# A change to a kernel

A Trainium2 kernel in raw Bass for eight cores. Each change is traced through the code before it is run; then its result is given, and at the end why.

## The inputs

The reference program's inputs, by name, type and shape, before any split over the cores:

~~~text
L0_attn_x: float32 [8, 512, 128]
L0_attn_W_DKV: float32 [128, 32]
L0_attn_W_UK: float32 [32, 128]
L0_attn_W_UV: float32 [32, 128]
L0_attn_W_UQ: float32 [128, 128]
L0_attn_W_O: float32 [128, 128]
L0_ffn_U1: float32 [128, 32]
L0_ffn_V1: float32 [32, 512]
L0_ffn_b1: float32 [512]
L0_ffn_U2: float32 [512, 32]
L0_ffn_V2: float32 [32, 128]
L0_ffn_b2: float32 [128]
L1_attn_W_A: float32 [128, 128]
L1_attn_W_B: float32 [128, 128]
L1_attn_W_C: float32 [128, 128]
L1_ffn_w_gate: int32 [384, 128]
L1_ffn_w_up: int32 [384, 128]
L1_ffn_w_down: int32 [128, 384]
~~~

## The kernel

This version passes the check below. Parts that the changes do not touch are left out, as marked.

~~~python
from contextlib import ExitStack
import numpy as np
import concourse.bass as bass
import concourse.mybir as mybir
F32 = mybir.dt.float32
BF16 = mybir.dt.bfloat16
I32 = mybir.dt.int32
ALU = mybir.AluOpType
ACT = mybir.ActivationFunctionType
AX_X = mybir.AxisListType.X
NCORES = 8
P = 128
SEQ = 512
BLK = SEQ // P
HEADS, HD = 16, 8
HH = HEADS // 2
HPQ = 4
QUADS = HEADS // HPQ
LAT = RANK = 32
FF = 512
FC = FF // P
HID = 384
HC = HID // P
SCALE = 1.0 / HD ** 0.5
PRODUCTS = ((0, 0), (0, 1), (1, 0), (1, 1), (0, 2), (2, 0))
PARTS = 3
MAX_ROW = 64
DIRECT = (0, 3)
MASKED = -1e30
EPS_LN = 1e-5
EPS_NORM = 1e-12
POWER_ITERS = 10
KRYLOV = POWER_ITERS + 2
NORMS = 2 * POWER_ITERS + 1
GAIN = 12.0
DEQUANT = 1.0 / 127.0
LEVELS = (7, 8, 9, 9)
POWERS = max(LEVELS) - 1
PAD = P // 2
LATE = 5
ONES_BF16_PAIR = float(np.array([0x3F803F80], np.uint32).view(np.float32)[0])
C_DKV, C_UKV, C_U1, C_V1, C_END = 0, P, 3 * P, 4 * P, 4 * P + FF
TILES = [(j, h, 1, P * (BLK - j)) for j in (0, 1) for h in range(4)]
TILES += [(2, 0, 2, 2 * P), (2, 2, 2, 2 * P), (3, 0, 4, P)]
NT = len(TILES)
NTILES = NT * QUADS
P_OFF = [0]
for _j in range(BLK):
    P_OFF.append(P_OFF[-1] + HPQ * P * (BLK - _j))
S1_ORDER = (10, 0, 1, 4, 5, 8, 2, 3, 6, 7, 9)
S2_ORDER = ((0, 1, 4, 5, 8, 2, 3, 6, 7, 9, 10),) + (QUADS - 1) * (tuple(range(NT)),)
S1_TILES_OF_PAIR = (6, 11)
NEGATIONS = ((0, 0), (0, 1), (1, 0), (2, 0), (3, 0), (3, 1))
WARM_START, WARM_FOLD, WARM_ROWS, WARM_ROWS_2 = 5, 1, 6, 2
MISC = [("spectral", 1), ("spectral", 2), ("spectral", 3), ("spectral", 4), ("spectral", 5), ("max_t", 0, 0),
        ("max_t", 0, 1), ("max_t", 1, 0), ("spectral", 6), ("max_t", 2, 0), ("ctx_t", 0), ("max_t", 3, 0),
        ("max_t", 3, 1), ("ctx_t", 1), ("spectral", 7), ("ctx_t", 2), ("power", 0), ("power", 1), ("power", 2),
        ("power", 3), ("power", 4), ("power", 5), ("power", 6), ("power", 7)]
def misc_filled(*what):
    return sum(use[0] != "power" for use in MISC[:MISC.index(what) + 1])
def misc_freed(*what):
    return sum(use[0] != "power" and not (use[0] == "max_t" and use[1] in DIRECT) for use in MISC[:MISC.index(what) + 1])
def last_max(n):
    return ("max_t", n, 1 if n in DIRECT else 0)
def s1_tile_of(k):
    n, p = divmod(k, NT)
    return (n,) + TILES[S1_ORDER[p]]
def s2_tile_of(k):
    n, p = divmod(k, NT)
    return (n,) + TILES[S2_ORDER[n][p]]
def exps_of_block(n, j):
    return NT * n + 1 + max(p for p, t in enumerate(S2_ORDER[n]) if TILES[t][0] == j)
def freed_before(k):
    return max(0, k - 2)
def build_program():
    nc = bass.Bass("TRN2", target_bir_lowering=False)
    def inp(name, shape, dt=F32):
        return nc.dram_tensor(name, shape, dt, kind="ExternalInput").ap()
    xT_in = inp("xT_in", [P, SEQ])
    wq_in = inp("wq_in", [P, P])
    w32_in = inp("w32_in", [LAT, C_END])
    wabc_in = inp("wabc_in", [P, 6, P])
    wo_in = inp("wo_in", [P, P])
    b1_in = inp("b1_in", [P, FC])
    u2_in = inp("u2_in", [P, FC, RANK])
    v2_in = inp("v2_in", [P, P])
    b2_in = inp("b2_in", [P, 1])
    wi_in = inp("wi_in", [P, 3 * HC, P], I32)
    out = nc.dram_tensor("out", [P, BLK, P], F32, kind="ExternalOutput").ap()
    with ExitStack() as ctx:
        def sb(name, shape, dt=F32):
            return ctx.enter_context(nc.sbuf_tensor(name, shape, dt))
        def sem(name):
            return ctx.enter_context(nc.semaphore(name))
        bank_s1 = ctx.enter_context(nc.psum_tensor("bank_s1", [P, 3, 512], F32))
        bank_s2 = ctx.enter_context(nc.psum_tensor("bank_s2", [P, 3, 512], F32))
        bank_ctx = ctx.enter_context(nc.psum_tensor("bank_ctx", [P, 512], F32))
        misc = ctx.enter_context(nc.psum_tensor("bank_misc", [P, 512], F32))
# ... lines 99 to 148 left out
        nrm = sb("nrm", [3, NORMS])
        scales = sb("scales", [3, NORMS])
        sig = sb("sig", [3, 4])
        dsig = sb("dsig", [3, 3])
        rsig = sb("rsig", [P, 3])
        wn = sb("wn", [P, 4, P])
        pw = sb("pw", [P, POWERS, 2, P])
        xn = sb("xn", [P, 4, BLK, P])
        x_t = sb("x_t", [P, 3, BLK, P])
        x_b = sb("x_b", [P, BLK, P])
        stats = sb("stats", [P, 4, BLK, 6])
        mv = sb("mv", [P, 4, BLK, 2])
        var_eps = sb("var_eps", [P, 4, BLK])
        rstd = sb("rstd", [P, 4, BLK])
        hid = sb("hid", [P, BLK, FC, P])
        low_rank = sb("low_rank", [P, BLK, P])
        h_sb = sb("h_sb", [P, max(LEVELS) + 1, PAD + SEQ])
        sil = sb("sil", [P, BLK, HC, P])
        hid2 = sb("hid2", [P, BLK, HC, P])
        scratch = sb("scratch", [P, 2])
        s_x = sem("x_transposed_loaded")
        s_wq = sem("query_weights_loaded")
        s_w32 = sem("low_rank_weights_loaded")
        s_w32b = sem("mlp_weights_loaded")
        s_wabc = sem("recurrence_weights_loaded")
        s_late = sem("late_inputs_loaded")
        s_const = sem("pool_constants_set")
        s_causalT = sem("transposed_mask_set")
        s_zero = sem("score_operands_preset")
        s_vset = sem("vector_constants_set")
        s_fold = sem("weights_folded")
        s_folded = sem("folds_copied")
        s_qkv = sem("queries_keys_values_done")
        s_hi = sem("high_parts_ready")
        s_mid = sem("middle_parts_ready")
        s_low = sem("low_parts_ready")
        s_rest = sem("rests_ready")
        s_v = sem("values_copied")
        s_rows = [sem(f"score_rows_of_half_{half}_placed") for half in range(2)]
        s_rows_pool = [sem(f"score_rows_of_half_{half}_placed_by_pool") for half in range(2)]
        s_pad = sem("state_padding_zeroed")
        s_wi = sem("integer_weights_loaded")
        s_wf = sem("integer_weights_scaled")
        s_sp = sem("spectral_steps_done")
        s_se = sem("spectral_steps_copied")
        s_sa = sem("spectral_squares_copied")
        s_warm = sem("warm_operand_set")
        s_dv = sem("spectral_vector_ops")
        s_mo = sem("spectral_products_ready")
        s_po = sem("spectral_pool_ops")
        s_sig = sem("inverse_sigmas_ready")
        s_wn = sem("matrices_normalised")
        s_pwd = sem("powers_done")
        s_pw = sem("powers_copied")
        s_mf = sem("misc_filled")
        s_mr = sem("misc_freed")
        s_s1 = sem("s1_tiles_done")
        s_max = sem("s1_tiles_reduced")
        s_nhi = sem("negated_max_high_ready")
        s_nm = sem("negated_max_ready")
        s_mdma = sem("max_rows_placed")
        s_mhead = [sem(f"max_rows_of_head_{h}_placed") for h in range(HPQ)]
        s_s2 = sem("s2_tiles_done")
        s_exp = sem("exp_tiles_done")
        s_msk = sem("prob_blocks_masked")
        s_pv = sem("pv_quads_done")
        s_cx = sem("contexts_copied")
        s_rs = sem("row_sums_inverted")
        s_lct = sem("last_context_halves_transposed")
        s_cn = sem("last_context_halves_normalised")
        s_ct = sem("context_halves_transposed_back")
        s_ctc = sem("context_halves_copied")
        s_y = [sem(f"branch_{k}_done") for k in range(4)]
        s_stats = [sem(f"norm_{k}_stats_ready") for k in range(4)]
        s_aggr = [sem(f"norm_{k}_moments_ready") for k in range(4)]
        s_eps = [sem(f"norm_{k}_variances_ready") for k in range(4)]
        s_root = [sem(f"norm_{k}_inverse_deviations_ready") for k in range(4)]
        s_norm = [sem(f"norm_{k}_done") for k in range(4)]
# ... lines 227 to 231 left out
        s_lr = sem("low_rank_done")
        s_lrc = sem("low_rank_copied")
        s_in = sem("recurrence_inputs_done")
        s_level = [sem(f"tile_{q}_levels_done") for q in range(4)]
        s_state = [sem(f"tile_{q}_states_ready") for q in range(4)]
        s_gate = sem("gate_done")
        s_up = sem("up_done")
        s_sil = sem("silu_done")
        s_hid2 = sem("hidden2_ready")
        s_out = sem("output_written")
        def rows_of_product(t, half):
            a, b = PRODUCTS[t][0], PARTS + PRODUCTS[t][1]
            return (qk_all[t * HD:(t + 1) * HD, half * HH:(half + 1) * HH, :, :],
                    parts[half * HH * HD:(half + 1) * HH * HD, a:b + 1:b - a, :])
        def direct_rows(h):
            return misc_bf[32 * h:32 * h + 2, 0:SEQ]
        def score_tile(bank, k, heads, cols):
            return bank[:, k % 3, 0:heads * cols].rearrange("p (h c) -> p h c", h=heads)
        B = [bank_s1[:, n, :] for n in range(3)] + [bank_s2[:, n, :] for n in range(3)] + [bank_ctx[:, :], misc[:, :]]
        LAST_CTX, CTX_BACK = (B[0], B[5]), (B[0], B[5])
        BRANCH = ((B[1], B[2], B[3], B[4]),) + 3 * ((B[3], B[4], B[3], B[4]),)
        TRANSPOSED = (B[5], B[6])
        HIDDEN, LOW_RANK, POWER = (B[0], B[1]), B[2], B[7]
        STATE = (B[0], B[1], B[2], B[7])
        GATE, UP = (B[0], B[2]), (B[1], B[7])
        def state(level, q, back=0):
            first = PAD + q * P - back
            return h_sb[:, level, first:first + P]
        block = ctx.enter_context(nc.Block())
        @block.sync
        def _(sp):
            sp.dma_start(w32[:, 0:C_U1], w32_in[:, 0:C_U1]).then_inc(s_w32, 16)
            sp.dma_start(wq[:, :], wq_in).then_inc(s_wq, 16)
            sp.dma_start(w32[:, C_U1:C_END], w32_in[:, C_U1:C_END]).then_inc(s_w32b, 16)
            sp.wait_ge(s_zero, 2)
            for t, ready, count in ((0, s_hi, 2), (2, s_mid, 1), (1, s_mid, 2), (4, s_low, 2)):
                sp.wait_ge(ready, count)
                dst, src = rows_of_product(t, 0)
                sp.dma_start(dst, src).then_inc(s_rows[0], 16)
            for t in (0, 2, 1, 5, 4):
                dst, src = rows_of_product(t, 1)
                sp.dma_start(dst, src).then_inc(s_rows[1], 16)
            sp.dma_start(wi[:, :, :], wi_in).then_inc(s_wi, 16)
            sp.dma_start(wo[:, :], wo_in).then_inc(s_late, 16)
            sp.dma_start(u2[:, :, :], u2_in).then_inc(s_late, 16)
            sp.dma_start(v2[:, :], v2_in).then_inc(s_late, 16)
            sp.dma_start(b1[:, :], b1_in).then_inc(s_late, 16)
            sp.dma_start(b2[:, :], b2_in).then_inc(s_late, 16)
            for n in range(QUADS):
                if n not in DIRECT:
                    sp.wait_ge(s_mr, misc_freed("max_t", n, 0))
                    sp.dma_start(q_all[MAX_ROW:MAX_ROW + 2, HPQ * n:HPQ * n + HPQ, :], max_rows[:, :]).then_inc(s_mdma, 16)
            for i in range(BLK):
                sp.wait_ge(s_norm[3], i + 1)
                sp.dma_start(out[:, i, :], xn[:, 3, i, :]).then_inc(s_out, 16)
            sp.wait_ge(s_out, 16 * BLK)
        @block.gpsimd
        def _(pool):
            nc.gpsimd.memset(ones[:, :], 1.0).then_inc(s_const, 1)
            nc.gpsimd.memset(causal[:, :], 0.0).then_inc(s_const, 1)
            nc.gpsimd.memset(causalT[:, :], 0.0).then_inc(s_causalT, 1)
            nc.gpsimd.affine_select(out=ident[:, :], in_=ones[:, :], compare_op=ALU.is_equal, fill=0.0, base=0,
                                    pattern=[[1, P]], channel_multiplier=-1)._wait_ge(s_const, 2).then_inc(s_const, 1)
            nc.gpsimd.affine_select(out=causal[:, :], in_=causal[:, :], compare_op=ALU.is_ge, fill=MASKED, base=0,
                                    pattern=[[-1, P]], channel_multiplier=1).then_inc(s_const, 1)
            nc.gpsimd.memset(qk_f32[:, :, 1, :], ONES_BF16_PAIR).then_inc(s_zero, 1)
            nc.gpsimd.tensor_copy(ident_bf[:, :], ident[:, :])._wait_ge(s_const, 3).then_inc(s_const, 1)
            nc.gpsimd.memset(pick[:, :, :], 0.0).then_inc(s_const, 1)
            pool.wait_ge(s_const, 6)
            for i in range(3):
                nc.gpsimd.memset(pick[:, i, i:i + 1], 1.0).then_inc(s_const, 1)
            nc.gpsimd.memset(minus_half[:, :], -0.5).then_inc(s_const, 1)
            nc.gpsimd.memset(halves[:, :], 0.5).then_inc(s_const, 1)
            nc.gpsimd.affine_select(out=causalT[:, :], in_=causalT[:, :], compare_op=ALU.is_ge, fill=MASKED, base=0,
                                    pattern=[[1, P]], channel_multiplier=-1)._wait_ge(s_causalT, 1).then_inc(s_causalT, 1)
            pool.wait_ge(s_zero, 2)
            pool.wait_ge(s_mid, 2)
            for half in range(2):
                dst, src = rows_of_product(3, half)
                pool.dma_start(dst, src).then_inc(s_rows_pool[half], 16)
            nc.gpsimd.memset(h_sb[:, :, 0:PAD], 0.0).then_inc(s_pad, 1)
            pool.wait_ge(s_se, 2)
            nc.gpsimd.tensor_tensor(root_gain[:, :], gain[:, :], halves[:, 0:1], ALU.pow)._wait_ge(s_const, 11).then_inc(s_po, 1)
            nc.gpsimd.tensor_scalar(eps_scaled[:, :], root_gain[:, :], EPS_NORM, None, ALU.mult)._wait_ge(s_po, 1).then_inc(s_po, 1)
            def odd_products():
                nc.gpsimd.tensor_tensor(moments_sb[:, :, 0:NORMS:2], us[:, :, 0:KRYLOV - 1], us[:, :, 1:KRYLOV], ALU.mult)._wait_ge(s_mr, misc_freed("spectral", 5)).then_inc(s_mo, 1)
            def even_products():
                nc.gpsimd.tensor_tensor(moments_sb[:, :, 1:NORMS:2], us[:, :, 1:KRYLOV - 1], us[:, :, 1:KRYLOV - 1], ALU.mult)._wait_ge(s_mr, misc_freed("spectral", 5)).then_inc(s_mo, 1)
            def roots():
                nc.gpsimd.tensor_tensor(nrm[:, :], nsq[:, :], halves[:, :], ALU.pow)._wait_ge(s_mr, misc_freed("spectral", 6)).then_inc(s_po, 1)
            def scale(k):
                before = ones[0:3, 0:1] if k == 0 else scales[:, k - 1:k]
                nc.gpsimd.tensor_scalar(scales[:, k:k + 1], before, eps_scaled[:, :], nrm[:, k:k + 1],
                                        ALU.mult, ALU.add)._wait_ge(s_po, k + 3).then_inc(s_po, 1)
            def sigma(step):
                if step == 0:
                    nc.gpsimd.tensor_tensor(sig[:, 0:1], scales[:, NORMS - 2:NORMS - 1], scales[:, NORMS - 1:NORMS],
                                            ALU.mult)._wait_ge(s_po, NORMS + 3).then_inc(s_sig, 1)
                elif step == 1:
                    nc.gpsimd.tensor_scalar(sig[:, 2:3], sig[:, 0:1], sig[:, 1:2], root_gain[:, :], ALU.mult, ALU.mult)._wait_ge(s_sig, 2).then_inc(s_sig, 1)
                else:
                    nc.gpsimd.tensor_scalar(dsig[:, :], ident[0:3, 0:3], sig[:, 2:3], None, ALU.mult)._wait_ge(s_sig, 3).then_inc(s_sig, 1)
            def mask(n, j):
                blk = probs[:, n % 2, P_OFF[j]:P_OFF[j + 1]].rearrange("p (h c) -> p h c", h=HPQ)[:, :, 0:P]
                nc.gpsimd.affine_select(out=blk, in_=blk, compare_op=ALU.is_ge, fill=0.0, base=0,
                                        pattern=[[0, HPQ], [1, P]], channel_multiplier=-1)._wait_ge(s_exp, exps_of_block(n, j)).then_inc(s_msk, 1)
            def dequant(c):
                nc.gpsimd.tensor_scalar(wf[:, c, :], wi[:, c, :], DEQUANT, None, ALU.mult)._wait_ge(s_wi, 16).then_inc(s_wf, 1)
            def root(stage, i):
                nc.gpsimd.tensor_tensor(rstd[:, stage, i:i + 1], var_eps[:, stage, i:i + 1], minus_half[:, :],
                                        ALU.pow)._wait_ge(s_eps[stage], i + 1).then_inc(s_root[stage], 1)
            dequant(0); dequant(1); even_products(); odd_products(); dequant(2); dequant(3); dequant(4); dequant(5)
            dequant(6); dequant(7); dequant(8); mask(0, 0); mask(0, 1); mask(0, 2); mask(0, 3); roots(); scale(0)
            scale(1); mask(1, 0); scale(2); scale(3); mask(1, 1); scale(4); mask(1, 2); mask(1, 3); scale(5)
            scale(6); scale(7); scale(8); scale(9); mask(2, 0); scale(10); scale(11); scale(12); scale(13)
            scale(14); mask(2, 1); scale(15); mask(2, 2); scale(16); mask(2, 3); scale(17); scale(18); scale(19)
            scale(20); sigma(0); sigma(1); sigma(2); root(0, 0); root(0, 1); root(0, 2); root(0, 3); root(1, 0)
            root(1, 1); root(1, 2); root(1, 3); root(2, 0); root(2, 1); root(2, 2); root(2, 3); root(3, 0)
            root(3, 1); root(3, 2); root(3, 3)
        @block.scalar
        def _(act):
            act.dma_start(xT[:, :], xT_in).then_inc(s_x, 16)
            act.dma_start(wabc[:, :, :], wabc_in).then_inc(s_wabc, 16)
            def copy(dst, src):
                return nc.scalar.activation(dst, src, ACT.Copy)
            copy(wkv[:, :], bank_s2[:, 0, 0:2 * P])._wait_ge(s_fold, 1).then_inc(s_folded, 1)
            for which in range(2):
                copy(parts[:, PARTS * which, :], bank_s1[:, which, :])._wait_ge(s_qkv, which + 1).then_inc(s_hi, 1)
            for which in range(2):
                copy(parts[:, PARTS * which + 1, :], rest[:, which, :])._wait_ge(s_rest, which + 1).then_inc(s_mid, 1)
            act.wait_ge(s_zero, 2)
            act.wait_ge(s_low, 1)
            dst, src = rows_of_product(5, 0)
            act.dma_start(dst, src).then_inc(s_rows[0], 16)
            act.wait_ge(s_qkv, 3)
            copy(v_aug[:, :, :, 0:HD], bank_s1[:, 2, :].rearrange("p (k h d) -> p k h d", k=BLK, h=HEADS))._wait_ge(s_vset, 1).then_inc(s_v, 1)
            def small(first, width):
                return misc[:, first:first + 3 * width].rearrange("p (i k) -> p i k", i=3)
            def copy_spectral(i):
                act.wait_ge(s_mf, misc_filled("spectral", i))
                if i == 2:
                    copy(us[:, :, 1:2], small(0, 1)).then_inc(s_mr, 1)
                    copy(m2[:, :, :], bank_s2[:, 0, 0:3 * P].rearrange("p (i c) -> p i c", i=3))._wait_ge(s_sp, 1).then_inc(s_sa, 1)
                elif i == 3:
                    copy(us[:, :, 2:4], small(0, 2)).then_inc(s_mr, 1)
                elif i == 4 or i == 5:
                    copy(us[:, :, 4 * i - 12:4 * i - 8], small(0, 4)).then_inc(s_mr, 1)
                elif i == 6:
                    copy(nsq[:, :], misc[0:3, 0:NORMS]).then_inc(s_mr, 1)
                else:
                    copy(rsig[:, :], misc[:, 0:3]).then_inc(s_mr, 1)
            def scale_w(to):
                src, m = ((0, 0), (3, 0), (4, 1), (5, 2))[to]
                nc.scalar.activation(wn[:, to, :], wabc[:, src, :], ACT.Copy, scale=rsig[:, m:m + 1])._wait_ge(s_mr, misc_freed("spectral", 7)).then_inc(s_wn, 1)
            def copy_m4():
                copy(m4[:, :, :], bank_s2[:, 2, 0:3 * P].rearrange("p (i c) -> p i c", i=3))._wait_ge(s_sp, 2).then_inc(s_sa, 1)
            def copy_w1():
                copy(w1[:, :], bank_ctx[:, :])._wait_ge(s_fold, 2).then_inc(s_folded, 1)
            copy_spectral(2)
            def exp(k):
                n, j, h0, heads, cols = s2_tile_of(k)
                if k % NT == 0 and n >= 2:
                    act.wait_ge(s_pv, n - 1)
                dst = probs[:, n % 2, P_OFF[j] + h0 * cols:P_OFF[j] + (h0 + heads) * cols]
                nc.scalar.activation(dst.rearrange("p (h c) -> p h c", h=heads), score_tile(bank_s2, k, heads, cols), ACT.Exp,
                                     scale=SCALE)._wait_ge(s_s2, k + 1).then_inc(s_exp, 1)
            def copy_max(n, h):
                if n in DIRECT:
                    copy(q_all[MAX_ROW:MAX_ROW + 2, HPQ * n + h, :], direct_rows(h))._wait_ge(s_mf, misc_filled("max_t", n, h // 2)).then_inc(s_mhead[h], 1)
                else:
                    if n - 1 not in DIRECT:
                        act.wait_ge(s_mdma, 16)
                    copy(max_rows[:, :], misc_bf[0:2 * HPQ, 0:SEQ])._wait_ge(s_mf, misc_filled("max_t", n, 0)).then_inc(s_mr, 1)
            def copy_ctx(n):
                if n >= 1:
                    act.wait_ge(s_mf, misc_filled("ctx_t", n - 1))
                copy(ctx_sb[:, :], bank_ctx[:, :])._wait_ge(s_pv, n + 1).then_inc(s_cx, 1)
            def copy_last_ctx(half):
                first, end = half * 2 * P, (half + 1) * 2 * P
                act.wait_ge(s_mf, misc_filled("ctx_t", QUADS - 2))
                copy(ctx_sb[:, first:end], bank_ctx[:, first:end])._wait_ge(s_pv, QUADS).then_inc(s_cx, 1)
            def gelu_table():
                nc.scalar.activation(scratch[:, 0:1], ones[:, 0:1], ACT.Gelu_apprx_tanh)._wait_ge(s_const, 1)
            def copy_ctx_back(half):
                copy(ctxT[:, half * 2 * P:(half + 1) * 2 * P], CTX_BACK[half][:, 0:2 * P])._wait_ge(s_ct, half + 1).then_inc(s_ctc, 1)
            def copy_t(stage, i):
                copy(x_t[:, stage, i, :], TRANSPOSED[i % 2][:, 0:P])._wait_ge(s_tp[stage], i + 1).then_inc(s_tc[stage], 1)
            def copy_power(k):
                copy(pw[:, k, :, :], POWER[:, 0:2 * P].rearrange("p (i c) -> p i c", i=2))._wait_ge(s_pwd, k + 1).then_inc(s_pw, 1)
            def gelu(i):
                if i == 0:
                    act.wait_ge(s_late, 16 * LATE)
                for c in range(FC):
                    chunk = nc.scalar.activation(hid[:, i, c, :], HIDDEN[i % 2][:, c * P:(c + 1) * P], ACT.Gelu_apprx_tanh,
                                                 bias=b1[:, c:c + 1]).then_inc(s_gelu, 1)
                    if c == 0:
                        chunk._wait_ge(s_h, i + 1)
            def copy_low(i):
                copy(low_rank[:, i, :], LOW_RANK[:, 0:P])._wait_ge(s_lr, i + 1).then_inc(s_lrc, 1)
            def silu_table():
                nc.scalar.activation(scratch[:, 1:2], ones[:, 0:1], ACT.Silu)
            def copy_input(i):
                copy(state(0, i), STATE[i][:, 0:P])._wait_ge(s_in, i + 1).then_inc(s_state[i], 1)
            def silu(i):
                gate = GATE[i % 2][:, 0:HID].rearrange("p (c n) -> p c n", c=HC)
                nc.scalar.activation(sil[:, i, :, :], gate, ACT.Silu)._wait_ge(s_gate, i + 1).then_inc(s_sil, 1)
# ... lines 438 to 450 left out
        def _(dve):
# ... lines 452 to 458 left out
            for which in range(2):
                v.tensor_tensor(rest[:, which, :], bank_s1[:, which, :], parts[:, PARTS * which, :], ALU.subtract)._wait_ge(s_hi, which + 1).then_inc(s_rest, 1)
            v.reciprocal(rfro[:, :], misc[:, 0:3])._wait_ge(s_mf, misc_filled("spectral", 1)).then_inc(s_dv, 1)
            v.reciprocal(rfro_p[:, :], misc[0:3, 4:5]).then_inc(s_mr, 1)
# ... lines 463 to 468 left out
            def reduce(k):
                n, j, h0, heads, cols = s1_tile_of(k)
                v.tensor_reduce(row_max[:, n % 2, h0:h0 + heads, BLK - 1 - j], score_tile(bank_s1, k, heads, cols),
                                AX_X, ALU.max)._wait_ge(s_s1, k + 1).then_inc(s_max, 1)
            def heads_of(n, pair):
                return slice(2 * pair, 2 * pair + 2) if n in DIRECT else slice(0, HPQ)
            def negate(n, pair):
                hs = heads_of(n, pair)
                if n >= 2:
                    dve.wait_ge(s_mf, misc_filled(*last_max(n - 2)))
                v.tensor_scalar(neg_max[:, n % 2, 0, hs, :], row_max[:, n % 2, hs, :], -1.0, None, ALU.mult)._wait_ge(s_max, NT * n + S1_TILES_OF_PAIR[pair if n in DIRECT else 1]).then_inc(s_nhi, 1)
            def negate_low(n, pair):
                hs = heads_of(n, pair)
                v.scalar_tensor_tensor(out=neg_max[:, n % 2, 1, hs, :], in0=row_max[:, n % 2, hs, :], scalar=-1.0,
                                       in1=neg_max[:, n % 2, 0, hs, :], op0=ALU.mult, op1=ALU.subtract)._wait_ge(s_nhi, NEGATIONS.index((n, pair)) + 1).then_inc(s_nm, 1)
            def copy_max(n, h):
                v.tensor_copy(q_all[MAX_ROW:MAX_ROW + 2, HPQ * n + h, :], direct_rows(h))._wait_ge(s_mf, misc_filled("max_t", n, h // 2)).then_inc(s_mhead[h], 1)
            def sigma_recip():
                v.reciprocal(sig[:, 1:2], nsq[:, NORMS - 1:NORMS])._wait_ge(s_mr, misc_freed("spectral", 6)).then_inc(s_sig, 1)
            def ctx_recip(n):
                c = misc[:, :].rearrange("p (k h c) -> p k h c", k=BLK, h=HPQ)
                v.reciprocal(rsum[:, n % 2, :, :], c[:, :, :, HD])._wait_ge(s_mf, misc_filled("ctx_t", n)).then_inc(s_rs, 1)
            def ctx_norm(n):
                c = misc[:, :].rearrange("p (k h c) -> p k h c", k=BLK, h=HPQ)
                dst = ctx_n[:, :, n * HPQ * HD:(n + 1) * HPQ * HD].rearrange("p k (h d) -> p k h d", h=HPQ)
                v.tensor_tensor(dst, c[:, :, :, 0:HD], rsum[:, n % 2, :, :].unsqueeze(3).to_broadcast([P, BLK, HPQ, HD]),
                                ALU.mult)._wait_ge(s_rs, n + 1).then_inc(s_mr, 1)
            def last_ctx_recip(half):
                c = LAST_CTX[half][:, 0:2 * P].rearrange("p (k h c) -> p k h c", k=2, h=HPQ)
                v.reciprocal(rsum[:, (QUADS - 1) % 2, 2 * half:2 * half + 2, :], c[:, :, :, HD])._wait_ge(s_lct, half + 1).then_inc(s_rs, 1)
            def last_ctx_norm(half):
                n, two = QUADS - 1, slice(2 * half, 2 * half + 2)
                c = LAST_CTX[half][:, 0:2 * P].rearrange("p (k h c) -> p k h c", k=2, h=HPQ)
                dst = ctx_n[:, two, n * HPQ * HD:(n + 1) * HPQ * HD].rearrange("p k (h d) -> p k h d", h=HPQ)
                v.tensor_tensor(dst, c[:, :, :, 0:HD], rsum[:, n % 2, two, :].unsqueeze(3).to_broadcast([P, 2, HPQ, HD]),
                                ALU.mult)._wait_ge(s_rs, n + half + 1).then_inc(s_cn, 1)
            def moments(stage, i):
                v.bn_stats(stats[:, stage, i, :], BRANCH[stage][i][:, 0:P])._wait_ge(s_y[stage], i + 1).then_inc(s_stats[stage], 1)
            def aggr(stage, i):
                v.bn_aggr(mv[:, stage, i, :], stats[:, stage, i, :])._wait_ge(s_stats[stage], i + 1).then_inc(s_aggr[stage], 1)
            def eps(stage, i):
                v.tensor_scalar(var_eps[:, stage, i:i + 1], mv[:, stage, i, 1:2], EPS_LN, None, ALU.add)._wait_ge(s_aggr[stage], i + 1).then_inc(s_eps[stage], 1)
            def norm(stage, i):
                v.tensor_scalar(xn[:, stage, i, :], BRANCH[stage][i][:, 0:P], mv[:, stage, i, 0:1], rstd[:, stage, i:i + 1],
                                ALU.subtract, ALU.mult)._wait_ge(s_root[stage], i + 1).then_inc(s_norm[stage], 1)
            def copy_t(stage, i):
                v.tensor_copy(x_t[:, stage, i, :], TRANSPOSED[i % 2][:, 0:P])._wait_ge(s_tp[stage], i + 1).then_inc(s_tc[stage], 1)
            def copy_b(i):
                if i == 0:
                    dve.wait_ge(s_late, 16 * LATE)
                v.tensor_scalar(x_b[:, i, :], TRANSPOSED[i % 2][:, 0:P], b2[:, :], None, ALU.add)._wait_ge(s_tp[0], i + 1).then_inc(s_xb, 1)
            def copy_power(k):
                v.tensor_copy(pw[:, k, :, :], POWER[:, 0:2 * P].rearrange("p (i c) -> p i c", i=2))._wait_ge(s_pwd, k + 1).then_inc(s_pw, 1)
            def add(k, q):
                v.tensor_tensor(state(k + 1, q), STATE[q][:, 0:P], state(k, q), ALU.add)._wait_ge(s_level[q], k + 1).then_inc(s_state[q], 1)
            def product(i):
                up = UP[i % 2][:, 0:HID].rearrange("p (c n) -> p c n", c=HC)
                dve.wait_ge(s_sil, i + 1)
                v.tensor_tensor(hid2[:, i, :, :], up, sil[:, i, :, :], ALU.mult)._wait_ge(s_up, i + 1).then_inc(s_hid2, 1)
# ... lines 528 to 551 left out
        def _(pe):
            mm, tr = nc.tensor.matmul, nc.tensor.transpose
            def keep_warm(bank, n):
                for _ in range(n):
                    mm(bank, warm[:, :], warm[:, :].unsqueeze(1).to_broadcast([P, BLK, P]), start=True, stop=True)
            pe.wait_ge(s_warm, 1)
            keep_warm(misc[:, :], WARM_START)
            mm(bank_s2[:, 0, 0:2 * P], w32[:, C_DKV:C_DKV + P], w32[:, C_UKV:C_UKV + 2 * P], start=True, stop=True)._wait_ge(s_w32, 16).then_inc(s_fold, 1)
            keep_warm(misc[:, :], WARM_FOLD)
            pe.wait_ge(s_x, 16)
            mm(bank_s1[:, 0, :], wq[:, :], xT[:, :], start=True, stop=True)._wait_ge(s_wq, 16).then_inc(s_qkv, 1)
            mm(bank_s1[:, 1, :], wkv[:, 0:P], xT[:, :], start=True, stop=True)._wait_ge(s_folded, 1).then_inc(s_qkv, 1)
            pe.wait_ge(s_wabc, 16)
            for m in range(3):
# ... lines 566 to 569 left out
            for i in range(BLK):
                last = mm(bank_s1[:, 2, i * P:(i + 1) * P], xT[:, i * P:(i + 1) * P], wkv[:, P:2 * P], start=True, stop=True)
            last.then_inc(s_qkv, 1)
            pe.wait_ge(s_w32b, 16)
            mm(bank_ctx[:, :], w32[:, C_U1:C_U1 + P], w32[:, C_V1:C_V1 + FF], start=True, stop=True).then_inc(s_fold, 1)
            pe.wait_ge(s_rest, 1)
            keep_warm(bank_s1[:, 0, :], WARM_ROWS)
            def use_misc(*what):
                if MISC.index(what) > 0:
                    last = MISC[MISC.index(what) - 1]
                    if last[0] == "power":
                        pe.wait_ge(s_pw, last[1] + 1)
                    elif last[0] == "max_t" and last[1] in DIRECT:
                        for h in () if what == ("max_t", last[1], 1) else range(2 + 2 * last[2]):
                            pe.wait_ge(s_mhead[h], DIRECT.index(last[1]) + 1)
                    else:
                        pe.wait_ge(s_mr, misc_freed(*last))
            def spectral(i):
                use_misc("spectral", i)
                def next_powers(matrix, first, width):
                    for m in range(3):
                        last = mm(misc[:, m * width:(m + 1) * width], matrix[:, m, :], us[:, m, first:first + width],
                                  start=True, stop=True)
                    last.then_inc(s_mf, 1)
                if i == 2:
                    pe.wait_ge(s_se, 1)
                    pe.wait_ge(s_folded, 1)
                    pe.wait_ge(s_vset, 2)
                    next_powers(m1, 0, 1)
                    for m in range(3):
                        last = mm(bank_s2[:, 0, m * P:(m + 1) * P], m1[:, m, :], m1[:, m, :], start=True, stop=True)
                    last.then_inc(s_sp, 1)
                elif i == 3:
                    pe.wait_ge(s_sa, 1)
                    next_powers(m2, 0, 2)
                    for m in range(3):
                        last = mm(bank_s2[:, 2, m * P:(m + 1) * P], m2[:, m, :], m2[:, m, :], start=True, stop=True)
                    last.then_inc(s_sp, 1)
                elif i == 4 or i == 5:
                    pe.wait_ge(s_sa, 2)
                    next_powers(m4, 4 * i - 16, 4)
                elif i == 6:
                    pe.wait_ge(s_mo, 2)
                    pe.wait_ge(s_const, 9)
                    for m in range(3):
                        last = mm(misc[0:3, 0:NORMS], pick[:, m, :], moments_sb[:, m, :], start=(m == 0), stop=(m == 2))
                    last.then_inc(s_mf, 1)
                else:
                    mm(misc[:, 0:3], ones[0:3, :], dsig[:, :], start=True, stop=True)._wait_ge(s_sig, 4).then_inc(s_mf, 1)
            def s1(k):
                n, j, h0, heads, cols = s1_tile_of(k)
                if k == 0 or k == NTILES // 2:
                    half = k // (NTILES // 2)
                    pe.wait_ge(s_rows[half], 16 * (len(PRODUCTS) - 1))
                    pe.wait_ge(s_rows_pool[half], 16)
                if k == 0:
                    pe.wait_ge(s_const, 5)
                    pe.wait_ge(s_rest, 2)
                if k == 2:
                    pe.wait_ge(s_v, 1)
                i = BLK - 1 - j
                dst = score_tile(bank_s1, k, heads, cols)
                for h in range(heads):
                    hh = HPQ * n + h0 + h
                    scores = mm(dst[:, h, :], q_all[:, hh, i * P:(i + 1) * P], k_all[:, hh, 0:cols], start=True, stop=False)
                    if h == 0 and freed_before(k) > 0:
                        scores._wait_ge(s_max, freed_before(k))
                    last = mm(dst[:, h, cols - P:cols], ident_bf[:, :], causal[:, :], start=False, stop=True)
                last.then_inc(s_s1, 1)
            def s2(k):
                n, j, h0, heads, cols = s2_tile_of(k)
                if n in DIRECT and j == 0:
                    pe.wait_ge(s_mhead[h0], DIRECT.index(n) + 1)
                elif n not in DIRECT and k % NT == 0:
                    pe.wait_ge(s_mdma, 16 * n)
                if k == NTILES - NT:
                    pe.wait_ge(s_causalT, 2)
                if k == 0:
                    pe.wait_ge(s_sa, 2)
                dst = score_tile(bank_s2, k, heads, cols)
                for h in range(heads):
                    hh = HPQ * n + h0 + h
                    in_psum = n == QUADS - 1
                    last = mm(dst[:, h, :], k_all[:, hh, j * P:(j + 1) * P], q_all[:, hh, j * P:SEQ], start=True, stop=not in_psum)
                    if h == 0 and freed_before(k) > 0:
                        last._wait_ge(s_exp, freed_before(k))
                    if in_psum:
                        last = mm(dst[:, h, 0:P], ident_bf[:, :], causalT[:, :], start=False, stop=True)
                last.then_inc(s_s2, 1)
            def pv(n, j):
                if j == 0:
                    pe.wait_ge(s_v, 1)
                    pe.wait_ge(s_folded, 2)
                    if n >= 1:
                        pe.wait_ge(s_cx, n)
                p_j = probs[:, n % 2, P_OFF[j]:P_OFF[j + 1]].rearrange("p (h c) -> p h c", h=HPQ)
                for h in range(HPQ):
                    last = mm(bank_ctx[32 * h:32 * h + HD + 1, j * P:SEQ], v_aug[:, j, HPQ * n + h, :], p_j[:, h, :],
                              start=(j == 0), stop=(j == BLK - 1))
                    if h == 0 and n < QUADS - 1:
                        last._wait_ge(s_msk, BLK * n + j + 1)
                    elif h == 0:
                        last._wait_ge(s_exp, exps_of_block(n, j))
                if j == BLK - 1:
                    last.then_inc(s_pv, 1)
            spectral(2)
            keep_warm(bank_s1[:, 0, :], WARM_ROWS_2)
            def max_t(n, half):
                use_misc("max_t", n, half)
                rows = neg_max[:, n % 2, :, :, :]
                if n in DIRECT:
                    for h in (2 * half, 2 * half + 1):
                        for i in range(BLK):
                            last = tr(direct_rows(h)[:, i * P:(i + 1) * P], rows[:, :, h, i], ident_bf[:, :])
                            if h == 2 * half and i == 0:
                                last._wait_ge(s_nm, NEGATIONS.index((n, half)) + 1)
                else:
                    for i in range(BLK):
                        last = tr(misc_bf[0:2 * HPQ, i * P:(i + 1) * P], rows.rearrange("p a h b -> p (a h) b")[:, :, i], ident_bf[:, :])
                        if i == 0:
                            last._wait_ge(s_nm, NEGATIONS.index((n, 0)) + 1)
                last.then_inc(s_mf, 1)
            def ctx_t(n):
                use_misc("ctx_t", n)
                for i in range(BLK):
                    last = tr(misc[:, i * P:(i + 1) * P], ctx_sb[:, i * P:(i + 1) * P], ident[:, :])
                    if i == 0:
                        last._wait_ge(s_cx, n + 1)
                last.then_inc(s_mf, 1)
            def last_ctx_t(half):
                if half == 0:
                    pe.wait_ge(s_max, NTILES)
                else:
                    pe.wait_ge(s_exp, NTILES)
                for i in range(2):
                    first = (2 * half + i) * P
                    last = tr(LAST_CTX[half][:, i * P:(i + 1) * P], ctx_sb[:, first:first + P], ident[:, :])
                    if i == 0:
                        last._wait_ge(s_cx, QUADS + half)
                last.then_inc(s_lct, 1)
            def ctx_back(half):
                if half == 0:
                    pe.wait_ge(s_mr, misc_freed("ctx_t", QUADS - 2))
                for i in range(2):
                    last = tr(CTX_BACK[half][:, i * P:(i + 1) * P], ctx_n[:, 2 * half + i, :], ident[:, :])
                    if i == 0:
                        last._wait_ge(s_cn, half + 1)
                last.then_inc(s_ct, 1)
            def tile(x, i):
                return x[:, i * P:(i + 1) * P]
            def residual(stage, i):
                dst = BRANCH[stage][i][:, 0:P]
                if stage == 0:
                    if i < 2:
                        pe.wait_ge(s_max, NTILES)
                    else:
                        pe.wait_ge(s_exp, NTILES)
                elif i < 2:
                    pe.wait_ge(s_norm[stage - 1], i + 3)
                else:
                    pe.wait_ge(s_norm[stage], i - 1)
                if stage == 0:
                    mm(dst, tile(xT, i), ident[:, :], start=True, stop=False)
                elif stage == 1:
                    mm(dst, x_b[:, i, :], ident[:, :], start=True, stop=False)._wait_ge(s_xb, i + 1)
                else:
                    mm(dst, x_t[:, stage - 1, i, :], ident[:, :], start=True, stop=False)._wait_ge(s_tc[stage - 1], i + 1)
            def branch(stage, i):
# ... lines 738 to 744 left out
                elif stage == 2:
                    if i == 0:
                        pe.wait_ge(s_wn, 4)
                    last = mm(dst, state(LEVELS[i], i), wn[:, 3, :], start=False, stop=True)._wait_ge(s_state[i], LEVELS[i] + 1)
                else:
                    for c in range(HC):
                        last = mm(dst, hid2[:, i, c, :], wf[:, 2 * HC + c, :], start=False, stop=(c == HC - 1))
# ... lines 752 to 754 left out
            def transpose(stage, i):
# ... lines 756 to 763 left out
                elif i == 0:
                    pe.wait_ge(s_ctc, 2)
                else:
                    pe.wait_ge(s_cx, QUADS + 1)
                tr(TRANSPOSED[i % 2][:, 0:P], xn[:, stage, i, :], ident[:, :])._wait_ge(s_norm[stage], i + 1).then_inc(s_tp[stage], 1)
            def power(k):
                if k == 0:
                    use_misc("power", k)
                    m, mT = wn[:, 0, :], wn[:, 1, :]
                else:
                    if MISC[MISC.index(("power", k)) - 1][0] != "power":
                        use_misc("power", k)
                    m, mT = pw[:, k - 1, 0, :], pw[:, k - 1, 1, :]
                first = mm(POWER[:, 0:P], mT, m, start=True, stop=True)
                if k == 0:
                    first._wait_ge(s_wn, 2)
                else:
                    first._wait_ge(s_pw, k)
                mm(POWER[:, P:2 * P], m, mT, start=True, stop=True).then_inc(s_pwd, 1)
            def hidden(i):
                if i == 0:
                    pe.wait_ge(s_ctc, 1)
                elif i == 1:
                    pe.wait_ge(s_norm[0], 1)
                else:
                    pe.wait_ge(s_gelu, FC * (i - 1))
                for c in range(FC):
                    last = mm(HIDDEN[i % 2][:, c * P:(c + 1) * P], tile(w1, c), x_t[:, 0, i, :], start=True, stop=True)
                    if c == 0:
                        last._wait_ge(s_tc[0], i + 1)
                last.then_inc(s_h, 1)
            def low(i):
                if i == 0:
                    pe.wait_ge(s_norm[0], 2)
                else:
                    pe.wait_ge(s_lrc, i)
                for c in range(FC):
                    last = mm(LOW_RANK[c * RANK:(c + 1) * RANK, 0:P], u2[:, c, :], hid[:, i, c, :], start=True, stop=True)
                    last._wait_ge(s_gelu, FC * i + c + 1)
                last.then_inc(s_lr, 1)
            def input(i):
                if i == 0:
                    pe.wait_ge(s_wn, 3)
                if i < 2:
                    pe.wait_ge(s_gelu, FC * (i + 3))
                elif i == 2:
                    pe.wait_ge(s_lrc, BLK)
                else:
                    pe.wait_ge(s_pw, POWERS)
                mm(STATE[i][:, 0:P], wn[:, 2, :], x_t[:, 1, i, :], start=True, stop=True)._wait_ge(s_tc[1], i + 1).then_inc(s_in, 1)
            def level(k, q):
                d = 1 << k
                if k >= 1 and q == max(0, k - LEVELS[0] + 1):
                    pe.wait_ge(s_pw, k)
                if k == 0 and q == 0:
                    pe.wait_ge(s_pad, 1)
                before = q - max(1, d // P)
                at = k if before < 0 else min(k, LEVELS[before])
                if d >= P:
                    pe.wait_ge(s_state[before], at + 1)
                mT = wn[:, 1, :] if k == 0 else pw[:, k - 1, 1, :]
                mm(STATE[q][:, 0:P], mT, state(at, q, d), start=True, stop=True)._wait_ge(s_state[q], k + 1).then_inc(s_level[q], 1)
            def gate(i):
                if i == 0:
                    pe.wait_ge(s_wf, 3 * HC)
                if i < 2:
                    pe.wait_ge(s_state[2 * i], LEVELS[2 * i] + 1)
                else:
                    pe.wait_ge(s_sil, i - 1)
                for c in range(HC):
                    last = mm(GATE[i % 2][:, c * P:(c + 1) * P], wf[:, c, :], x_t[:, 2, i, :], start=True, stop=True)
                    if c == 0:
                        last._wait_ge(s_tc[2], i + 1)
                last.then_inc(s_gate, 1)
            def up(i):
                for c in range(HC):
                    last = mm(UP[i % 2][:, c * P:(c + 1) * P], wf[:, HC + c, :], x_t[:, 2, i, :], start=True, stop=True)
                    if c == 0 and i < 2:
                        last._wait_ge(s_state[2 * i + 1], LEVELS[2 * i + 1] + 1)
                    elif c == 0:
                        last._wait_ge(s_hid2, i - 1)
                last.then_inc(s_up, 1)
# ... lines 846 to 870 left out
_PROGRAM = {}
def kernel(L0_attn_x, L0_attn_W_DKV, L0_attn_W_UK, L0_attn_W_UV, L0_attn_W_UQ, L0_attn_W_O,
# ... lines 873 to 876 left out
    def by_dim(w):
        return np.asarray(w).reshape(-1, 2, HH, HD).transpose(0, 1, 3, 2).reshape(-1, P)
    A, B, C = (np.asarray(w) for w in (L1_attn_W_A, L1_attn_W_B, L1_attn_W_C))
    shared = {
# ... lines 881 to 888 left out
        "v2_in": np.ascontiguousarray(np.tile(np.asarray(L0_ffn_V2), (FC, 1))),
# ... lines 890 to 902 left out
~~~

## The check

Each version is built for the chip and then run in the instruction-level simulator with its race detector on. The run must end, and the outputs must be finite and agree with the reference within bounds. A version can fail by a data race, a semaphore race, a deadlock, NaN or inf, wrong values, a read of memory that it has not written, or a refusal by the build. The simulator fills memory that was never written with NaN and refuses most reads of bytes that still belong to an earlier tile.

## Change 1, to the kernel above

~~~diff
--- before.py
+++ after.py
@@ -51,7 +51,7 @@
 S2_ORDER = ((0, 1, 4, 5, 8, 2, 3, 6, 7, 9, 10),) + (QUADS - 1) * (tuple(range(NT)),)
 S1_TILES_OF_PAIR = (6, 11)
 NEGATIONS = ((0, 0), (0, 1), (1, 0), (2, 0), (3, 0), (3, 1))
-WARM_START, WARM_FOLD, WARM_ROWS, WARM_ROWS_2 = 5, 1, 6, 2
+WARM_START, WARM_FOLD, WARM_ROWS, WARM_ROWS_2, WARM_LANDED = 5, 3, 6, 8, 5
 MISC = [("spectral", 1), ("spectral", 2), ("spectral", 3), ("spectral", 4), ("spectral", 5), ("max_t", 0, 0),
         ("max_t", 0, 1), ("max_t", 1, 0), ("spectral", 6), ("max_t", 2, 0), ("ctx_t", 0), ("max_t", 3, 0),
         ("max_t", 3, 1), ("ctx_t", 1), ("spectral", 7), ("ctx_t", 2), ("power", 0), ("power", 1), ("power", 2),
@@ -185,7 +185,7 @@
         s_rest = sem("rests_ready")
         s_v = sem("values_copied")
         s_rows = [sem(f"score_rows_of_half_{half}_placed") for half in range(2)]
-        s_rows_pool = [sem(f"score_rows_of_half_{half}_placed_by_pool") for half in range(2)]
+        s_rows_pool = [sem(f"score_rows_of_half_{half}_placed_by_pool") for half in range(1)]
         s_pad = sem("state_padding_zeroed")
         s_wi = sem("integer_weights_loaded")
         s_wf = sem("integer_weights_scaled")
@@ -268,7 +268,9 @@
                 sp.wait_ge(ready, count)
                 dst, src = rows_of_product(t, 0)
                 sp.dma_start(dst, src).then_inc(s_rows[0], 16)
-            for t in (0, 2, 1, 5, 4):
+            sp.wait_ge(s_rows[0], 16 * (len(PRODUCTS) - 1))
+            sp.wait_ge(s_rows_pool[0], 16)
+            for t in (0, 2, 1, 3, 5, 4):
                 dst, src = rows_of_product(t, 1)
                 sp.dma_start(dst, src).then_inc(s_rows[1], 16)
             sp.dma_start(wi[:, :, :], wi_in).then_inc(s_wi, 16)
@@ -306,9 +308,8 @@
                                     pattern=[[1, P]], channel_multiplier=-1)._wait_ge(s_causalT, 1).then_inc(s_causalT, 1)
             pool.wait_ge(s_zero, 2)
             pool.wait_ge(s_mid, 2)
-            for half in range(2):
-                dst, src = rows_of_product(3, half)
-                pool.dma_start(dst, src).then_inc(s_rows_pool[half], 16)
+            dst, src = rows_of_product(3, 0)
+            pool.dma_start(dst, src).then_inc(s_rows_pool[0], 16)
             nc.gpsimd.memset(h_sb[:, :, 0:PAD], 0.0).then_inc(s_pad, 1)
             pool.wait_ge(s_se, 2)
             nc.gpsimd.tensor_tensor(root_gain[:, :], gain[:, :], halves[:, 0:1], ALU.pow)._wait_ge(s_const, 11).then_inc(s_po, 1)
@@ -340,13 +341,14 @@
             def root(stage, i):
                 nc.gpsimd.tensor_tensor(rstd[:, stage, i:i + 1], var_eps[:, stage, i:i + 1], minus_half[:, :],
                                         ALU.pow)._wait_ge(s_eps[stage], i + 1).then_inc(s_root[stage], 1)
-            dequant(0); dequant(1); even_products(); odd_products(); dequant(2); dequant(3); dequant(4); dequant(5)
-            dequant(6); dequant(7); dequant(8); mask(0, 0); mask(0, 1); mask(0, 2); mask(0, 3); roots(); scale(0)
-            scale(1); mask(1, 0); scale(2); scale(3); mask(1, 1); scale(4); mask(1, 2); mask(1, 3); scale(5)
-            scale(6); scale(7); scale(8); scale(9); mask(2, 0); scale(10); scale(11); scale(12); scale(13)
-            scale(14); mask(2, 1); scale(15); mask(2, 2); scale(16); mask(2, 3); scale(17); scale(18); scale(19)
-            scale(20); sigma(0); sigma(1); sigma(2); root(0, 0); root(0, 1); root(0, 2); root(0, 3); root(1, 0)
-            root(1, 1); root(1, 2); root(1, 3); root(2, 0); root(2, 1); root(2, 2); root(2, 3); root(3, 0)
+            even_products(); odd_products(); mask(0, 0); mask(0, 1); mask(0, 2); mask(0, 3); roots(); scale(0)
+            scale(1); dequant(0); mask(1, 0); scale(2); scale(3); dequant(1); mask(1, 1); scale(4); mask(1, 2)
+            mask(1, 3); scale(5); scale(6); dequant(2); scale(7); dequant(3); scale(8); scale(9); mask(2, 0)
+            scale(10); scale(11); dequant(4); scale(12); scale(13); scale(14); mask(2, 1); scale(15); mask(2, 2)
+            scale(16); mask(2, 3); scale(17); scale(18); scale(19); scale(20); sigma(0); sigma(1); sigma(2)
+            dequant(5); dequant(6); dequant(7); dequant(8)
+            root(0, 0); root(0, 1); root(0, 2); root(0, 3); root(1, 0); root(1, 1); root(1, 2); root(1, 3)
+            root(2, 0); root(2, 1); root(2, 2); root(2, 3); root(3, 0)
             root(3, 1); root(3, 2); root(3, 3)
         @block.scalar
         def _(act):
@@ -620,8 +622,9 @@
                 n, j, h0, heads, cols = s1_tile_of(k)
                 if k == 0 or k == NTILES // 2:
                     half = k // (NTILES // 2)
-                    pe.wait_ge(s_rows[half], 16 * (len(PRODUCTS) - 1))
-                    pe.wait_ge(s_rows_pool[half], 16)
+                    pe.wait_ge(s_rows[half], 16 * (len(PRODUCTS) - (half == 0)))
+                    if half == 0:
+                        pe.wait_ge(s_rows_pool[0], 16)
                 if k == 0:
                     pe.wait_ge(s_const, 5)
                     pe.wait_ge(s_rest, 2)
@@ -674,6 +677,9 @@
                     last.then_inc(s_pv, 1)
             spectral(2)
             keep_warm(bank_s1[:, 0, :], WARM_ROWS_2)
+            for landed in range(1, len(PRODUCTS) - 1):
+                pe.wait_ge(s_rows[0], 16 * landed)
+                keep_warm(bank_s1[:, 0, :], WARM_LANDED)
             def max_t(n, half):
                 use_misc("max_t", n, half)
                 rows = neg_max[:, n % 2, :, :, :]
~~~

### Trace

1. The diff, in order.
 - Constants: `WARM_FOLD` 1 to 3, `WARM_ROWS_2` 2 to 8, new `WARM_LANDED` = 5.
 - `s_rows_pool` shrinks to one semaphore.
 - SP: after four half-0 row DMAs, waits on `s_rows[0]` and `s_rows_pool[0]`; half-1 list gains t = 3; `s_rows[1]`.
 - Pool: one row DMA (half 0) instead of two.
 - Pool list: `dequant` calls moved later; `wi`, `wf`, `s_wf`.
 - PE `s1`: the threshold on `s_rows[half]` depends on the half; the pool wait is only for half 0.
 - PE: new loop of four waits on `s_rows[0]`, each followed by 5 warm matmuls into `bank_s1[:, 0, :]`.

2. Warm counts. `keep_warm(misc[:, :], WARM_FOLD)` runs 3 matmuls into `misc` with `start=True, stop=True`, before the spectral work. It sits between warm writes on the same PE queue, and the Trainium skill's page "TensorE: Matmul & The Clock Gate" says matmuls start and end in program order. `warm` is covered by `pe.wait_ge(s_warm, 1)`. More trips add no reader.

3. `WARM_ROWS_2` = 8 and the new loop both write bank 0 of `bank_s1`. Does anyone still read it? Its readers are the Scalar copy to `parts[:, 0, :]` (counted in `s_hi`) and the Vector subtraction for which = 0, which waits for `s_hi` 1 and increments `s_rest`. `pe.wait_ge(s_rest, 1)` precedes the first warm write there, so both reads are finished. The next writer is `s1(0)`, slot 0 % 3 = 0, on the same engine and opening with `start=True`. The later Vector read of that tile waits for `s_s1` 1. The bank is clean.

4. `s_rows_pool` has length 1. Uses left in printed lines: `[0]` in SP, Pool and `s1`. `s1` guards it with `if half == 0`, so k = 22 (NTILES // 2 with NT = 11, NTILES = 44) does not index slot 1.

5. Half-1 counts. The list (0, 2, 1, 3, 5, 4) is six DMAs, 96. `s1(22)` waits for 16 * (6 - 0) = 96, the full total. `s1(0)` waits for 16 * (6 - 1) = 80 on `s_rows[0]`: SP gives t = 0, 2, 1, 4 (64) and Scalar gives t = 5 (16), total 80. It also waits for 16 from Pool. Those thresholds are totals.

6. Source data for t = 3, half 1: `PRODUCTS[3]` = (1, 1), so `a` = 1, `b` = 4, the two middle parts. SP passed `wait_ge(s_mid, 2)` earlier. Destination rows 24:32 of `qk_all`, heads 8:16, are preset under `s_zero` 2, also waited for by SP. Nothing is read early.

7. Can SP's new waits lock up? `s_rows[0]` 80 needs Scalar's t = 5, which waits only for `s_zero` 2 and `s_low` 1 after the copies. Pool's DMA needs `s_zero` 2 and `s_mid` 2. Neither needs a half-1 row or `wi`. SP proceeds, and `wi` merely loads later.

8. Pool's order. `dequant` still runs 0 to 8 in order; each waits for `s_wi` 16 and gives one `s_wf`. The only printed consumer, `gate(0)`, waits for 3 * HC = 9, the total. `scale(k)` waits for `s_po` k + 3, a count that `dequant` never touches: `scale(0)` needs 3 = two gains plus `roots`. `mask` still runs in the order (0,0) to (2,3), matching `BLK * n + j + 1`. The last four `dequant` calls stand after `sigma(2)` and before `root(0, 0)`; their input does not depend on `root`, so no cycle arises.

9. The new PE loop. `range(1, len(PRODUCTS) - 1)` is 1, 2, 3, 4, so PE waits for 16, 32, 48 and 64. Can it block for ever? The row DMAs need `s_hi`, `s_mid`, `s_low`, which follow from `s_qkv` 2 and `s_rest`. PE issued those products earlier. The Vector lines that make the low parts are partly left out (463 to 468), so their exact waits are unseen; the printed waits around them refer to `spectral(1)` and earlier work. No printed line gives a cycle.

10. Which increments meet each value? SP's lines are:
 `sp.wait_ge(ready, count)` ... `sp.dma_start(dst, src).then_inc(s_rows[0], 16)`
 for t = 0 after `s_hi` 2, t = 2 after `s_mid` 1, t = 1 after `s_mid` 2, t = 4 after `s_low` 2. SP never waits for one DMA's completion before issuing the next. Scalar adds `act.dma_start(dst, src).then_inc(s_rows[0], 16)` for t = 5 after `s_low` 1. So five DMAs add to one semaphore.

11. First trip, threshold 16: t = 0 may still be in flight when t = 2 is issued, since `s_mid` 1 does not depend on t = 0. The page "DMA: Bandwidth & Descriptors" says that with two DMAs in flight on one semaphore, a threshold can be passed by a mixture of their engine increments, and completion is not first-in, first-out per issuing engine. So 16 can be eight from t = 0 and eight from t = 2.

12. Middle and last trips. Threshold 48 can be {0, 2, 1} or {0, 2, 5}: t = 1 comes from SP behind `s_mid` 2, t = 5 from Scalar behind `s_low` 1, with no edge between their completions. Threshold 64 can be {0, 2, 1, 5} or {0, 2, 1, 4}: t = 4 waits for `s_low` 2, not for t = 5 to land. Even if each queue were first-in, first-out, two queues add here and 64 is ambiguous.

13. Is the ambiguity closed by something else? Nothing read after these waits uses the rows: the warm matmuls read only `warm`. So no stale byte results and values stay right; `s1(0)` still waits for the total 80. But the wait itself is one that different increments can meet, which does not depend on what follows it. Printed counterparts keep away from this: `s_late` is waited for only at 16 * LATE, `s_out` at 16 * BLK.

14. Is `s_mdma` a counterexample at 16 then 32? Its second DMA waits for `s_mr` from `copy_max(2, ...)`, which follows `act.wait_ge(s_mdma, 16)`. The increments are chained there. In the new loop no such chain exists.

15. Weighing. Banks, counts, source parts, Pool order and the new SP waits all hold. The one fault is the set of intermediate waits 16, 32, 48, 64 on `s_rows[0]`, fed by unordered DMAs from SP and Scalar. It follows from the missing edges rather than from timing. The forecast is a semaphore race reported at PE's new loop, first at threshold 16.

Verdict before the run: it fails with a semaphore race (chance of passing: 8 in 100).

### Result

The version failed with a semaphore race.

~~~text
SemaphoreRace: PE (I-578) waits for semaphore $118 score_rows_of_half_0_placed >= 16, which can be met by SP (I-51) (incremented it to 16) and also by SP (I-57) (incremented it to 80): on hardware the wait may pass after either.
~~~

## Trying a fix

Steps 10 to 12 found it: PE's first wait on $118 for 16 is met by SP's I-51 or I-57; the instruction spacing fits t = 0 and t = 4. Waits for 32, 48 and 64 share the slip. Each tracked DMA needs its own semaphore.

~~~diff
--- before.py
+++ after.py
@@ -187,4 +187,5 @@
         s_rows = [sem(f"score_rows_of_half_{half}_placed") for half in range(2)]
         s_rows_pool = [sem(f"score_rows_of_half_{half}_placed_by_pool") for half in range(1)]
+        s_landed = {t: sem(f"score_rows_of_product_{t}_landed") for t in (0, 2, 1, 5)}
         s_pad = sem("state_padding_zeroed")
         s_wi = sem("integer_weights_loaded")
@@ -268,6 +269,8 @@
                 sp.wait_ge(ready, count)
                 dst, src = rows_of_product(t, 0)
-                sp.dma_start(dst, src).then_inc(s_rows[0], 16)
-            sp.wait_ge(s_rows[0], 16 * (len(PRODUCTS) - 1))
+                sp.dma_start(dst, src).then_inc(s_landed.get(t, s_rows[0]), 16)
+            for landed in s_landed.values():
+                sp.wait_ge(landed, 16)
+            sp.wait_ge(s_rows[0], 16)
             sp.wait_ge(s_rows_pool[0], 16)
             for t in (0, 2, 1, 3, 5, 4):
@@ -365,5 +368,5 @@
             act.wait_ge(s_low, 1)
             dst, src = rows_of_product(5, 0)
-            act.dma_start(dst, src).then_inc(s_rows[0], 16)
+            act.dma_start(dst, src).then_inc(s_landed[5], 16)
             act.wait_ge(s_qkv, 3)
             copy(v_aug[:, :, :, 0:HD], bank_s1[:, 2, :].rearrange("p (k h d) -> p k h d", k=BLK, h=HEADS))._wait_ge(s_vset, 1).then_inc(s_v, 1)
@@ -623,6 +626,8 @@
                 if k == 0 or k == NTILES // 2:
                     half = k // (NTILES // 2)
-                    pe.wait_ge(s_rows[half], 16 * (len(PRODUCTS) - (half == 0)))
+                    pe.wait_ge(s_rows[half], 16 if half == 0 else 16 * len(PRODUCTS))
                     if half == 0:
+                        for landed in s_landed.values():
+                            pe.wait_ge(landed, 16)
                         pe.wait_ge(s_rows_pool[0], 16)
                 if k == 0:
@@ -678,6 +683,6 @@
             spectral(2)
             keep_warm(bank_s1[:, 0, :], WARM_ROWS_2)
-            for landed in range(1, len(PRODUCTS) - 1):
-                pe.wait_ge(s_rows[0], 16 * landed)
+            for landed in s_landed.values():
+                pe.wait_ge(landed, 16)
                 keep_warm(bank_s1[:, 0, :], WARM_LANDED)
             def max_t(n, half):
~~~

Products 0, 2, 1 and 5 each raise a semaphore of their own to 16, and product 4 alone raises s_rows[0], so every wait on them is for a full total. SP and s1(0) still wait for all five DMAs and for Pool's. PE's loop needs nothing later than s_low 1, as its threshold of 64 did. Risks are the four added semaphores against the 256 on the core, of which some are reserved, with some declarations unseen, and a fault hidden behind the reported one; both look small. Chance of passing: 88 in 100.

The patched version passed the check.

The pass confirms that the reported race is gone and that the run ends; the patched version was not run on a chip. A semaphore for each tracked DMA is one cure and not the only one: the try's "needs its own semaphore" is too strict, since issuing the uncounted DMAs only after the counted ones have landed would also make a partial count safe. The patch cures the fault and keeps SP's and `s1(0)`'s full gate and all four warm bursts. It gives up opening them in whatever order rows land: they now follow t = 0, 2, 1, 5. The four `landed` waits added in `s1(0)` repeat waits that PE has already passed, so no run proves them needed.

## Why change 1 failed

A wait for a partial count of a semaphore that several DMAs increment is safe only where each increment that it does not count is ordered after the wait or after the increments that it counts. PE's wait for 16 is meant for t = 0, and the other four DMAs on `s_rows[0]` are ordered after neither. The message names two increments that can meet this wait, and the Trainium skill's page "DMA: Bandwidth & Descriptors" says that DMAs in flight on one semaphore can fill a count together. Before the change no printed line waited for a part of this semaphore's total: `s1(0)` waited for all 80.

On a chip the failing waits could pass early, but they guard only warm matmuls that read `warm`. `s1(0)` still waits for 80, plus 16 from Pool, so by the code the results would stay right; this was not run on a chip.

The trace in hindsight. Steps 10 to 13 decided it and hold. The result adds that the detector objects already at 16, between two DMAs of SP, so the increments of these two DMAs on SP's queue are not taken as ordered, and that harmless use of the wait does not excuse it.

Step 2 is loose in "It sits between warm writes": `keep_warm(misc[:, :], WARM_FOLD)` stands between the fold matmul into `bank_s2[:, 0, 0:2 * P]` and the `wq` matmul into `bank_s1[:, 0, :]`. Its "before the spectral work" also leans on the omitted lines 566 to 569. Step 9 rests in part on the omitted Vector lines 463 to 468, and says so; the patched version ran to its end with PE waiting for t = 0, 2, 1 and 5. No second fault showed.

To carry over. When a wait is added at a partial count of a semaphore that several DMAs increment, check that each increment it does not count is ordered after the wait or after the increments it counts, for example because the later DMAs are issued only once the counted ones have landed. The counted DMAs need no order among themselves. Without that order, wait for the full total or use separate semaphores, even if the wait merely paces filler work.
